# A change to a kernel

A Trainium2 kernel in raw Bass. Each change is traced through the code before it is run; then its result is given, and at the end why.

## The inputs

The reference program's inputs, by name, type and shape:

~~~text
x: float32 [3125, 64]
src: int32 [100000]
dst: int32 [100000]
edge_attr_32: float32 [100000, 32]
L1_gnn_We: float32 [32, 64]
L1_gnn_be: float32 [64]
L1_gnn_W1: float32 [64, 64]
L1_gnn_b1: float32 [64]
L1_gnn_gamma: float32 [64]
L1_gnn_beta: float32 [64]
L1_gnn_W2: float32 [64, 64]
L1_gnn_b2: float32 [64]
L2_gnn_W: float32 [64, 64]
L2_gnn_b: float32 [64]
L2_gnn_Wr: float32 [64, 64]
L2_gnn_br: float32 [64]
L3_gnn_W: float32 [64, 256]
L3_gnn_att_src: float32 [1, 4, 64]
L3_gnn_att_dst: float32 [1, 4, 64]
L3_gnn_bias: float32 [64]
~~~

## The kernel

This version passes the check below. Parts that the changes do not touch are left out, as marked.

~~~python
from contextlib import ExitStack
import concourse.bass as bass
from concourse import mybir
ALU = mybir.AluOpType
ACT = mybir.ActivationFunctionType
AX = mybir.AxisListType.X
F32 = mybir.dt.float32
F16 = mybir.dt.float16
BF16 = mybir.dt.bfloat16
I32 = mybir.dt.int32
P = 128
LO = 2048.0
# ... lines 13 to 15 left out
    def add(self, ins):
        ins.then_inc(self.sem, 1)
        self.n += 1
        return ins
    def here(self):
        self.eng.wait_ge(self.sem, self.base + self.n)
# ... lines 22 to 26 left out
def gnn_kernel(nc, x, dst, edges, We, be, W1, b1, gamma, beta, W2, b2, Wl, bl, Wr, br, Wg, att_s, att_d, bias_g, out):
    N, D = out.shape
    E = dst.shape[0]
    DE = edges.shape[1] - 2
    T = -(-N // P)
# ... lines 32 to 43 left out
    H = att_s.shape[1]
    TP = T * P
    BL = [(t, min(4, T - t)) for t in range(0, T, 4)]
    NB = len(BL)
    HOPS = 10
# ... lines 49 to 54 stand in the diff
    STT_FIRST = (8, 18)
    STT_LAST = (20,)
    STT = ((9, 20), (8, 17), (8, 17), (8, 18), (8, 15, 20))
    SPLIT_LAST = (1, 5, 16, 19, 22)
    SPLIT = ((2, 13, 20, 22), (1, 4, 7, 10, 13, 16, 19, 22), (1, 4, 7, 10, 13, 16, 19, 22), (1, 4, 7, 10, 13, 16, 19, 22), (1, 7, 19))
    NG = 5
    NT = T // NG
    BANKS = ((0, 3, 2, 4, 5), (1, 0, 3, 2, 4), (5, 1, 0, 3, 2), (4, 5, 1, 0, 2), (3, 4, 5, 1, 2))
# ... lines 63 to 65 left out
    SEED = float(0x5F3759DF)
# ... lines 67 to 69 left out
    NODES = ((0, 6), (2, 11), (6, 13), (9, 13))
    WIDE = [(T * (b_ - a_) + 1) // 2 * 2 for a_, b_ in NODES]
    OK = [sum(WIDE[:k]) for k in range(K + 1)]
    UNITS = ((0, 3), (3, 7), (7, WG))
    U = 4
    LAG = 3
    NU = len(UNITS)
    GE = 125
# ... lines 78 to 84 stand in the diff
    with ExitStack() as ctx:
        def sb(name, shape, dt):
            return ctx.enter_context(nc.sbuf_tensor(name, shape, dt))
        def ps(name, shape, dt=F32):
            return ctx.enter_context(nc.psum_tensor(name, shape, dt))
        def sem(name):
            return ctx.enter_context(nc.semaphore(name))
        C = sb("C", [P, T, TP], F16)
        eaT = sb("eaT", [P, TP], F32)
        spare = sb("spare", [P, NG * P // 2], F32)
        ident = spare[:, P:2 * P]
        ident16 = spare[:, 2 * P:NG * P // 2].bitcast(F16)
        row64 = sb("row64", [S1, 1], F32)
        eps_c = sb("eps_c", [P, 1], F32)
        wts = sb("wts", [P, 6 * D], F32)
        weS = wts[0:S1, 0:D]
        w1 = wts[:, D:2 * D]
        w2 = wts[0:S1, 2 * D:3 * D]
        vecs = sb("vecs", [D, 3], F32)
        wlr = wts[0:D, 3 * D:5 * D]
        wlrT = wts[:, 5 * D:6 * D]
        cold = sb("cold", [P, GS + H + 12 * T + 3 * D], F32)
        wg = cold[:, 0:H * D].rearrange("p (h d) -> p h d", h=H)
        wa = cold[:, H * D:GS + H].rearrange("p (e h) -> p e h", e=2)
        nrm = cold[:, GS + H:GS + H + 12 * T].rearrange("p (a t) -> p a t", t=T)
        biases = cold[:, GS + H + 12 * T:].rearrange("p (a d) -> p a d", d=D)
        starts_row = nrm[0:1].rearrange("p a t -> p (a t)")[:, 0:256].bitcast(I32)
        small = sb("small", [P, 64], F32)
        mv = sb("mv", [P, NG, 2], F32)
        onesP = sb("onesP", [P, 1], F32)
        one16 = sb("one16", [P, 1], BF16)
        chk = sb("chk", [P, 3], F32)
        chk1 = sb("chk1", [1, 8], F32)
        flag = sb("flag", [1, 2], I32)
        sd = sb("sd", [P, NG], F32)
# ... lines 120 to 147 left out
        xs = sb("xs", [P, T, D], F32)
# ... lines 149 to 158 left out
            bst = lb("bst", [D, NB, 6], F32)
            bnv = lb("bnv", [D, 8], F32)
        F = sb("F", [P, T, 4 * S1], F16)
        FN = sb("FN", [P, T, 2 * S1], F16)
# ... lines 163 to 176 stand in the diff
        E2 = ex[:].rearrange("p (a b) h t -> p a b h t", b=2)[:, :, 0]
        Vx1 = sb("Vx1", [P, NT, 2, S1], F32)
        acc = xs
        xT = eaT[:, 0:TP // 2].bitcast(F16)
        VW = 2 * NT * S1
        Vx = (eaT[:, TP // 2:TP // 2 + VW].rearrange("p (t e c) -> p t e c", e=2, t=NT), Vx1[:])
# ... lines 183 to 189 left out
        wsq = z[:].rearrange("p s n c -> p (s n c)")[:, 2 * H * D:2 * H * D + GS + H]
        w32 = zT[:].rearrange("p s c -> p (s c)")[:, 0:GS + H]
        w16 = zT[:].rearrange("p s c -> p (s c)")[:, 2 * P * 2:2 * P * 2 + (GS + H) // 2].bitcast(F16)
        l16 = zT[:].rearrange("p s c -> p (s c)")[:, 3 * P * 2:3 * P * 2 + (GS + H) // 2].bitcast(F16)
        amax = sb("amax", [P, 2, 2 * H], F32)
        Cs = C[:].rearrange("p t j -> p (t j)")
# ... lines 196 to 215 left out
        g_tabs = gb(T * GS, F32).rearrange("p (t c) -> p t c", c=GS)
        g_tabd = gb(T * 2 * H, F32).rearrange("p (t c) -> p t c", c=2 * H)
        g_rs = gb(GS, F32)
# ... lines 219 to 233 left out
        ts_d = nc.dram_tensor("ts_d", (TP, GS), F32).ap()
        td_d = nc.dram_tensor("td_d", (TP, 2 * H), F32).ap()
        bank = ps("bank", [P, 8, 512])
# ... lines 237 to 284 left out
        def steps(h, b, t):
            return sum(by_act(h_, b_, t_) for h_ in range(H) for b_ in range(NG) for t_ in range(T) if (h_, b_, t_) <= (h, b, t))
        def lines(a_, z_):
            return bass.AP(dst.tensor, dst.offset + a_ * RC * ROW - ROW, [[RC * ROW, z_ - a_], [1, (RC + 1) * ROW]])
# ... lines 289 to 292 left out
        APART = {}
        for h_ in range(H):
            for b_ in range(NG):
                for t_ in range(T):
                    if apart(h_, b_, t_):
                        APART[h_, b_, t_] = len(APART)
        def unit_of(mi):
            return mi // (NG * T), mi // T % NG, mi % T
# ... lines 301 to 310 left out
        def pairs_of(t0):
            return F[:, t0:t0 + NT, :].rearrange("p t (e l c) -> p (t e) l c", e=2, l=2)
# ... lines 313 to 401 left out
        s_post = sem("s_post")
# ... lines 403 to 407 left out
        s_c2 = sem("s_c2")
        s_ring = sem("s_ring")
# ... lines 410 to 414 left out
        s_rowsout = sem("s_rowsout")
# ... lines 416 to 424 left out
        s_fhi = sem("s_fhi")
# ... lines 426 to 443 left out
        def _(sp):
# ... lines 445 to 465 left out
            for o_, i_ in ((w2[0:D, :], W2),
                           (w2[D:S1, :], b2[None, :]), (wlr[:, 0:D], Wl), (wlr[:, D:2 * D], Wr), (wg[0:D], Wg.rearrange("k (h d) -> k h d", h=H)),
                           (wg[D:P], Wg.rearrange("k (h d) -> k h d", h=H)),
                           (biases[:, 0], bl[None, :].to_broadcast([P, D])), (biases[:, 1], br[None, :].to_broadcast([P, D])),
                           (biases[:, 2], bias_g[None, :].to_broadcast([P, D]))):
# ... lines 471 to 479 left out
            for e, a_ in enumerate((att_s, att_d)):
                sp.dma_start(att[:, e], a_.to_broadcast([P, H, D])).then_inc(s_att, 16)
# ... lines 482 to 495 left out
                    sp.wait_ge(g_tab, kk * 16 + 16)
                    sp.sem_inc(g_pad, 1)
                    chunks(kk + 1)
            for kk in range(13):
                general_hop(kk, kk % 2)
            sp.wait_ge(s_minusrow, 1)
            sp.dma_start(minus_dram.rearrange("h (t p) -> (h t) p", p=P), minus_row[:]).then_inc(s_rowsout, 16)
            sp.wait_ge(s_flag3, 1)
            dense3 = sp.value_load(flag[0:1, 1:2], min_val=0, max_val=1)
            with sp.If(dense3 == 0):
                sp.wait_ge(g_tabs_r, 1)
                sp.dma_start(ts_d.rearrange("(t p) c -> p t c", p=P), g_tabs).then_inc(g_tab3, 16)
                sp.wait_ge(g_tab3, 16)
                with sp.Fori(0, GC) as ch:
                    sp.wait_ge(g_done3, ch + 1)
                    sp.dma_start(g_raw[0:GE, :], edges[bass.ds(ch * GE, GE), :]).then_inc(g_load3, 16)
                sp.wait_ge(g_tabd_r, 1)
                sp.dma_start(td_d.rearrange("(t p) c -> p t c", p=P), g_tabd).then_inc(g_tab3, 16)
                sp.wait_ge(g_tab3, 32)
                with sp.Fori(0, H) as h:
                    with sp.Fori(0, GC) as ch:
                        sp.wait_ge(g_done3, h * GC + (ch + (GC + 1)))
                        sp.dma_start(g_raw[0:GE, :], edges[bass.ds(ch * GE, GE), :]).then_inc(g_load3, 16)
            with sp.Else():
                sp.wait_ge(s_rowsout, 16)
                for blk in range(1, H * NG):
                    if blk >= 2:
                        sp.wait_ge(s_M, (blk - 1) * T)
                    else:
                        sp.wait_ge(s_whl, 1)
                    b_ = blk % NG
                    sp.dma_start(nadS[blk % 2], minus_dram[blk // NG:blk // NG + 1, b_ * NG * P:(b_ + 1) * NG * P].to_broadcast([P, NG * P])).then_inc(s_nadl[blk % 2], 16)
            for b in range(NG):
                t0 = b * NT
                sp.wait_ge(s_fin, b + 1)
                if b == NG - 1:
                    sp.dma_start(out[t0 * P:(t0 + FRONT) * P, :].rearrange("(t p) d -> p t d", p=P), acc[:, t0:t0 + FRONT, :]).then_inc(s_out, 16)
                    sp.wait_ge(s_end, 1)
                    sp.dma_start(out[(t0 + FRONT) * P:(T - 1) * P, :].rearrange("(t p) d -> p t d", p=P), acc[:, t0 + FRONT:T - 1, :]).then_inc(s_out, 16)
                    sp.wait_ge(s_end, 2)
                    sp.dma_start(out[(T - 1) * P:N, :], acc[0:LAST, T - 1, :]).then_inc(s_out, 16)
                else:
                    sp.dma_start(out[t0 * P:(t0 + NT) * P, :].rearrange("(t p) d -> p t d", p=P), acc[:, t0:t0 + NT, :]).then_inc(s_out, 16)
            sp.wait_ge(s_out, 16 * (NG + 2))
        @block.gpsimd
        def _(pool):
# ... lines 542 to 556 left out
            pool.memset(C[:, :, NW:TP], 0.0).then_inc(s_iota, 1)
# ... lines 558 to 561 left out
            def side(kk, b):
# ... lines 563 to 565 left out
                pool.tensor_tensor(xc[:, b % 2, 0:n, :], xs[:, t0:t0 + n, :], nrm[:, 3, t0:t0 + n, None].to_broadcast([P, n, D]), ALU.mult).then_inc(s_xc, 1)
# ... lines 567 to 598 left out
            for b, (t0, n) in enumerate(BL):
# ... lines 600 to 606 left out
                pool.tensor_tensor(xc[:, b % 2, 0:n, :], xs[:, t0:t0 + n, :], biases[:, 0:1, :].to_broadcast([P, n, D]), ALU.add).then_inc(s_g, 1)
                pool.wait_ge(s_g, b + 2)
                pool.tensor_tensor(xc[:, b % 2, 0:n, :], xc[:, b % 2, 0:n, :], biases[:, 1:2, :].to_broadcast([P, n, D]), ALU.add).then_inc(s_xc, 1)
# ... lines 610 to 632 left out
        def _(act):
# ... lines 634 to 636 left out
            act.activation(small[0:1, 59:60], onesP[0:1, :], ACT.Copy)
# ... lines 638 to 647 left out
            def positions(i, k):
                par = k % 2
                act.wait_ge(s_ki, i * 2 + (k + 1))
                act.activation(pl2[:, par], ki[:, 1, :, :, None].to_broadcast([P, WG, K, 2]), ACT.Copy).then_inc(s_pl, 1)
            def high_attrs(i, k, u):
                w0, w1_ = HALVES[u]
                act.wait_ge(s_raw[k % 2], i * (16 * WG) + 16 * WG * (k // 2 + 1))
                act.activation(eahl[:, w0 * K:w1_ * K, 0:DE], attrs(k % 2, w0, w1_), ACT.Copy).then_inc(s_hi, 1)
            def low_attrs(i, k, u):
                w0, w1_ = HALVES[u]
                act.wait_ge(s_dif, i * 4 + (k * 2 + u + 1))
                act.activation(eahl[:, w0 * K:w1_ * K, DE:2 * DE], attrs(k % 2, w0, w1_), ACT.Copy, scale=LO).then_inc(s_lo, 1)
            def evict(i, par, w):
                wi = i * (2 * WG) + (par * WG + w)
                act.wait_ge(s_ohused, wi + (AGO + 1))
                act.activation(C[:, :, bass.ds(wi * W, W)], pk[w % RING][:, 0:KEY].rearrange("p (j t) -> p t j", t=T), ACT.Copy).then_inc(s_evict, 1)
            def edge_part(g):
                act.activation(eaT[0:D, bass.ds(g * (WG * W), WG * W)], bank[0:D, 6, 0:WG * W], ACT.Copy).then_inc(s_mev, 1)
            def build_group(i, par, more, before_it=True):
                for w in range(WG):
# ... lines 668 to 680 left out
                    if w == 4 and not before_it:
                        act.wait_ge(s_wet, 1)
                        act.activation(weT[:], bank[0:D, 6, 0:S1], ACT.Copy).then_inc(s_weT, 1)
                    if w == 8 and not before_it:
                        act.wait_ge(s_ew, 1)
                        act.activation(weS[:], bank[0:S1, 6, P:P + D], ACT.Copy).then_inc(s_weS, 1)
                act.activation(eaT[0:S1, bass.ds((i * 2 + par) * (WG * W), WG * W)], pea[par][0:65, 0:WG * W], ACT.Copy).then_inc(s_eaev, 1)
# ... lines 688 to 692 left out
            act.activation(w1[D:P, :], w1[D:P, :], ACT.Copy, scale=1.0 / LO).then_inc(s_wes, 1)
            act.activation(weS[DE:2 * DE, :], weS[DE:2 * DE, :], ACT.Copy, scale=1.0 / LO).then_inc(s_wes, 1)
# ... lines 695 to 701 left out
            def low(kk, b, extra=0):
# ... lines 703 to 713 left out
                act.activation(plo[:, b % 2, 0:n, :], bank[:, b, 0:n * 2 * D].rearrange("p (t c) -> p t c", c=2 * D)[:, :, D:2 * D], ACT.Copy, scale=1.0 / LO).then_inc(s_plo, 1)
# ... lines 715 to 733 left out
            def l1_turned(b):
# ... lines 735 to 738 left out
                act.activation(zT[:, b % 2, 0:n * P], bank[:, b, 0:n * P], ACT.Copy).then_inc(s_at, 1)
# ... lines 740 to 745 left out
            def relu(b):
                t0, n = BL[b]
                act.activation(eaT[0:D, t0 * P:(t0 + n) * P], eaT[0:D, t0 * P:(t0 + n) * P], ACT.Relu, bias=bnv[:, 5:6], scale=bnv[:, 4:5]).then_inc(s_relu, 1)
# ... lines 749 to 752 left out
            def applied(b):
                t0, n = BL[b]
                act.wait_ge(s_rs, b + 1)
                for j in range(n):
                    last = act.activation(xs[:, t0 + j, :], sum2(b)[:, j, :], ACT.Identity, bias=shift2(b)[:, j:j + 1], scale=inv2(b)[:, j:j + 1])
# ... lines 758 to 769 left out
            def l2_take(b):
                n = BL[b][1]
                act.wait_ge(s_m7, b + 1)
                act.activation(zT[:, b % 2, 0:n * P], bank[:, 7, 0:n * P], ACT.Copy).then_inc(s_oT, 1)
            def high_x(b):
                t0, n = BL[b]
                act.wait_ge(s_x3, b + 1)
                act.activation(V[:, b % 2, 0:n, :], xs[:, t0:t0 + n, :], ACT.Copy, scale=LO).then_inc(s_xh, 1)
                act.activation(GH[:, 1, t0:t0 + n, 0:D], xs[:, t0:t0 + n, :], ACT.Copy).then_inc(s_xh, 1)
            def turned(b):
                t0, n = BL[b]
                act.wait_ge(s_xt, b + 1)
                act.activation(xT[:, t0 * P:(t0 + n) * P], bank[:, b, 0:n * P], ACT.Copy).then_inc(s_xT, 1)
            def high_f(h, g):
                gi = h * NG + g
                t0 = g * NT
# ... lines 786 to 792 stand in the diff
            for b in range(NB + 4):
                if b < NB:
                    low(12, b)
                if 1 <= b <= NB:
# ... lines 797 to 807 left out
            act.activation(ex[:], ex[:], ACT.Exp, scale=1.0 / XS).then_inc(s_exp, 1)
# ... lines 809 to 811 left out
            dense3 = act.value_load(flag[0:1, 1:2], min_val=0, max_val=1)
            with act.If(dense3 == 1):
                def take(h, b):
                    act.wait_ge(s_Mu, unit(h, b, T - 1) + 1)
# ... lines 816 to 822 stand in the diff
                        if blk:
                            act.wait_ge(s_nadl[blk % 2], 16 * ((blk + 1) // 2))
                        else:
                            act.wait_ge(s_nads, 1)
                        for t in range(T):
                            mi = unit(h, b, t)
# ... lines 829 to 836 left out
                            if by_act(h, b, t):
                                if mi >= RB:
                                    act.wait_ge(s_Mu, mi - RB + 1)
                                    if unit_of(mi - RB) in APART:
                                        act.wait_ge(s_N, APART[unit_of(mi - RB)] + 1)
                                act.activation(Mr[:, mi % RB, :], nadS[blk % 2], ACT.Sigmoid, bias=steep[:, h, t:t + 1], scale=-STEEP / XS).then_inc(s_step, 1)
                act.activation(small[0:1, 63:64], onesP[0:1, :], ACT.Sqrt)
                act.wait_ge(s_post, H * NG - 1)
# ... lines 845 to 851 stand in the diff
                act.wait_ge(s_rs, NB + 1)
                for j in range(FRONT):
                    t = (NG - 1) * NT + j
                    last = act.activation(acc[:, t, :], acc[:, t, :], ACT.Identity, bias=small[:, 40 + j:41 + j], scale=small[:, 32 + j:33 + j])
# ... lines 856 to 866 left out
        def _(v):
# ... lines 868 to 870 left out
            c.add(v.memset(jump[:, :, ROW:ROW + 1], float(ROW)))
            for k in range(8):
                c.here()
                c.add(v.tensor_scalar(bound[:, 2 ** k:2 ** (k + 1)], bound[:, 0:2 ** k], float(W * 2 ** k), None, ALU.add))
# ... lines 875 to 883 left out
            v.tensor_tensor(jump[:, :, 0:ROW], own_rows[:, 1:], own_rows[:, 0:RC], ALU.subtract).then_inc(s_jump, 1)
# ... lines 885 to 887 left out
            for b in range(2):
# ... lines 889 to 894 left out
                v.tensor_scalar(starts_row[:, b * P:(b + 1) * P], bank[0:1, b, 0:P], -float(ROW), 0.0, ALU.add, ALU.max).then_inc(s_startrow, 1)
            v.wait_ge(s_iota, 7)
            def pairs(ap, n):
                return ap.rearrange("p (n e) -> p n e", e=2)[:, None, :, :].to_broadcast([P, n, ap.shape[1] // 2, 2])
            def along(one_hots, ramp, values):
                n = ramp.shape[1]
                v_ = values.rearrange("p w k -> p (w k)").rearrange("p (m e) -> p m e", e=2)[:, None, :, :].to_broadcast([P, n, NC // 2, 2])
                return v.tensor_tensor(one_hots.rearrange("p n (m e) -> p n m e", e=2), ramp[:, :, None, :].to_broadcast([P, n, NC // 2, 2]), v_, ALU.is_equal)
            def keys(i, k, step):
# ... lines 904 to 906 left out
                if step == 0:
# ... lines 908 to 912 left out
                    c.add(v.tensor_tensor(dl16[:], edge[:, :, :, 1], woff[:], ALU.subtract))
                    v.tensor_scalar(ki[:, 1], edge[:, :, :, 0], 127, None, ALU.bitwise_and).then_inc(s_ki, 1)
                else:
                    v.wait_ge(s_kt, i * 2 + (k + 1))
                    c.add(v.scalar_tensor_tensor(key2[:, par], dl16[:, :, :, None].to_broadcast([P, WG, K, 2]), float(T), ki[:, 0, :, :, None].to_broadcast([P, WG, K, 2]), ALU.mult, ALU.add))
                    c.add(v.tensor_scalar(woff[:], woff[:], float(W * WG), None, ALU.add))
# ... lines 919 to 921 left out
            def rest(i, k, u):
                w0, w1_ = HALVES[u]
                v.wait_ge(s_hi, i * 4 + (k * 2 + u + 1))
                v.tensor_tensor(attrs(k % 2, w0, w1_), attrs(k % 2, w0, w1_), eahl[:, w0 * K:w1_ * K, 0:DE], ALU.subtract).then_inc(s_dif, 1)
            def build_unit(i, par, u):
# ... lines 927 to 930 left out
                for k in range(K):
                    half = WIDE[k] // 2
                    v.tensor_tensor(ohk[:, o:o + n, OK[k]:OK[k + 1]].rearrange("p w (n e) -> p w n e", e=2), pairs(iota_key[:, OK[k]:OK[k + 1]], n),
                                    key2[:, par, w0:w1_, k, None, :].to_broadcast([P, n, half, 2]), ALU.is_equal)
                v.tensor_tensor(ohp[:, o:o + n].rearrange("p w k (n e) -> p (w k) n e", e=2), pairs(iota_p[:], n * K),
                                pl2[:, par, w0:w1_].rearrange("p w k e -> p (w k) e")[:, :, None, :].to_broadcast([P, n * K, P // 2, 2]), ALU.is_equal).then_inc(s_oh, 1)
# ... lines 937 to 958 left out
            def norms():
                c.add(v.reciprocal(nrm[:, 4:6, :], nrm[:, 0:2, :]))
                c.here()
                c.add(v.tensor_scalar(nrm[:, 7, :], nrm[:, 4, :], LO, None, ALU.mult))
            def more_norms():
# ... lines 964 to 966 left out
                c.add(v.tensor_scalar(nrm[:, 9, :], nd, LO, None, ALU.mult))
                c.here()
                c.add(v.tensor_scalar(nrm[:, 2, :], nrm[:, 6, :], 0.9 * LO, None, ALU.mult))
                c.add(v.tensor_tensor(nrm[:, 10, :], nrm[:, 9, :], nd, ALU.mult))
                c.add(v.tensor_scalar(nrm[:, 3, :], ns, 0.1 * LO, None, ALU.mult))
                c.here()
            def cols(row, t0, n):
                return nrm[:, row, t0:t0 + n, None].to_broadcast([P, n, D])
            def split(src, par, t0, n, shows=True):
                c.here()
                c.add(v.tensor_scalar(GH[:, par, t0:t0 + n, 0:D], src, 1.0 / LO, None, ALU.mult))
# ... lines 978 to 996 left out
            v.tensor_reduce(chk[:, 2:3], sent, AX, ALU.add).then_inc(s_degacc, 1)
# ... lines 998 to 1001 left out
            c.add(v.tensor_reduce(chk[:, 0:1], bank[:, 7, 0:T], AX, ALU.add))
# ... lines 1003 to 1005 left out
            v.tensor_reduce(chk[:, 1:2], small[:, 0:T], AX, ALU.add).then_inc(s_chk, 1)
# ... lines 1007 to 1009 left out
            c.add(v.tensor_scalar(chk1[:, 0:1], bank[0:1, 7, 256:257], float(E), None, ALU.is_equal))
            c.add(v.tensor_scalar(chk1[:, 1:2], bank[0:1, 7, 257:258], 0.0, None, ALU.is_equal))
            c.add(v.tensor_scalar(chk1[:, 3:4], bank[0:1, 7, 258:259], float(E), None, ALU.is_equal))
            c.here()
            c.add(v.tensor_tensor(chk1[:, 4:5], chk1[:, 0:1], chk1[:, 1:2], ALU.mult))
            c.here()
            c.add(v.tensor_tensor(chk1[:, 2:3], chk1[:, 4:5], chk1[:, 3:4], ALU.mult))
            c.here()
            v.tensor_copy(flag[:, 0:1], chk1[:, 2:3]).then_inc(s_flag, 1)
# ... lines 1019 to 1028 left out
            with v.If(dense == 0):
                v.wait_ge(g_cst, 5)
                with v.Fori(0, GC) as ch:
# ... lines 1032 to 1037 left out
                    v.tensor_tensor(g_tmp[0:GE, :], ea_, g_ea[0:GE, 0:DE], ALU.subtract).then_inc(g_vA, 1)
                    v.tensor_scalar(g_ohs[0:GE, :], g_iota[0:GE, :], g_sd[0:GE, 0:1], None, ALU.is_equal).then_inc(g_vA, 1)
                    v.wait_ge(g_vA, ch * 6 + 5)
                    v.tensor_scalar(g_ea[0:GE, DE:2 * DE], g_tmp[0:GE, :], LO, None, ALU.mult).then_inc(g_vA, 1)
# ... lines 1042 to 1096 left out
            def weights(step):
                if step == 0:
# ... lines 1099 to 1103 left out
                    c.add(v.memset(part[D:P, 0:1], 1.0 / LO))
                    c.add(v.memset(part[D:P, 1:2], 0.0))
                    c.here()
                    c.add(v.tensor_reduce(wa, att[:], AX, ALU.add))
# ... lines 1108 to 1110 left out
                    v.tensor_tensor(wsq[:, H * D:GS + H], wa_, wa_, ALU.mult).then_inc(s_wsq, 1)
                elif step == 1:
                    c.add(v.tensor_scalar(w32[:, 0:H * D], wg.rearrange("p h d -> p (h d)"), XS, None, ALU.mult))
                    c.add(v.tensor_scalar(w32[:, H * D:GS + H], wa.rearrange("p e h -> p (e h)"), XS, None, ALU.mult))
# ... lines 1115 to 1117 left out
                    c.add(v.tensor_tensor(l16, w32, w16, ALU.subtract))
                    c.add(v.tensor_scalar(whl[:, 0, :], w16, part[:, 0:1], None, ALU.mult))
                    c.here()
                    c.add(v.tensor_scalar(whl[:, 1, :], l16, part[:, 1:2], None, ALU.mult))
                elif step == 2:
                    c.here()
                    v.tensor_scalar(nad_w[:], whl[:, :, GS:GS + 1].to_broadcast([P, 2, P]), -1.0, None, ALU.mult).then_inc(s_whl, 1)
                else:
                    v.wait_ge(s_wsqs, 1)
                    c.add(v.tensor_reduce(wmax[:], bank[0:1, 7, 0:GS + H], AX, ALU.max))
                    c.add(v.tensor_copy(wlrT[:], bank[:, 7, 3 * P:3 * P + D]))
            v.sem_inc(s_xcu, 2)
            general_hop(0)
            for b in range(NB):
                l0_block(0, b, 1)
                if 1 <= b <= 4:
                    weights(b - 1)
# ... lines 1135 to 1139 left out
            def norm(m, y, n, o):
# ... lines 1141 to 1153 left out
                for j in range(n):
                    last = v.tensor_scalar(o[:, j, :], y[:, j, :], mv[:, j, 0:1], small[:, 32 + j:33 + j], ALU.subtract, ALU.mult)
# ... lines 1156 to 1158 left out
            for b, (t0, n) in enumerate(BL):
# ... lines 1160 to 1166 left out
                c.add(v.tensor_scalar(V[:, b % 2, 0:n, :], xb, LO, None, ALU.mult))
# ... lines 1168 to 1183 left out
            v.tensor_tensor(bnv[:, 5:6], vecs[:, 2:3], bnv[:, 6:7], ALU.subtract).then_inc(s_bn, 1)
# ... lines 1185 to 1226 left out
            def low_x(b):
                t0, n = BL[b]
                v.wait_ge(s_xh, 2 * b + 2)
                v.scalar_tensor_tensor(GH[:, 1, t0:t0 + n, D:2 * D], GH[:, 1, t0:t0 + n, 0:D], -LO, V[:, b % 2, 0:n, :], ALU.mult, ALU.add).then_inc(s_xl, 1)
            v.wait_ge(s_cst, 3)
            v.memset(own16, XS ** 0.5).then_inc(s_own, 1)
            for b in range(NB + 3):
                if b < NB:
# ... lines 1235 to 1239 left out
                    own = bass.AP(C[:].tensor, C[:].offset + t0 * (TP + P), [list(C[:].ap[0]), [TP + P, n], [1, P]])
                    v.tensor_tensor(own, own, ident16[:, None, :].to_broadcast([P, n, P]), ALU.add).then_inc(s_self, 1)
# ... lines 1242 to 1255 left out
            c.add(v.tensor_reduce(amax[:, 0, 0:H], asad[:, 0], AX, ALU.max))
            c.add(v.tensor_reduce(amax[:, 0, H:2 * H], asad[:, 0], AX, ALU.min))
# ... lines 1258 to 1260 left out
            c.add(v.tensor_scalar(steep[:], asad[:, 0], STEEP / XS, None, ALU.mult))
            v.wait_ge(s_A, 1)
            Ab = amax[:, 1, 0:H, None].to_broadcast([P, H, T])
            c.add(v.tensor_tensor(ex[:, 0], asad[:, 0], Ab, ALU.subtract))
            c.add(v.tensor_tensor(ex[:, 1], asad[:, 1], Ab, ALU.add))
            c.add(v.tensor_tensor(chk1[:, 0:H], amax[0:1, 1, 0:H], amax[0:1, 1, H:2 * H], ALU.add))
            c.here()
            c.add(v.tensor_scalar(ex[:, 2:4], ex[:, 0:2], 0.2, None, ALU.mult))
            c.add(v.tensor_reduce(chk1[:, 4:5], chk1[:, 0:H], AX, ALU.max))
            c.here()
            c.add(v.tensor_tensor(mx, ex[:, 1], ex[:, 3], ALU.max))
            c.add(v.tensor_scalar(chk1[:, 6:7], chk1[:, 4:5], WIDEST * XS, None, ALU.is_le))
# ... lines 1273 to 1279 stand in the diff
            c.add(v.tensor_tensor(chk1[:, 4:5], chk1[:, 5:6], flag[:, 0:1], ALU.mult))
# ... lines 1281 to 1288 stand in the diff
                t0 = g * NT
                v.wait_ge(s_xw, gi + 1)
                if gi >= 2:
                    v.wait_ge(s_F, gi - 1)
                v.tensor_tensor(Vx[gi % 2], pxw[:, :, None, :].to_broadcast([P, NT, 2, S1]),
                                E2[:, :, h, t0:t0 + NT].rearrange("p e t -> p t e")[:, :, :, None].to_broadcast([P, NT, 2, S1]), ALU.mult).then_inc(s_vx, 1)
# ... lines 1295 to 1298 left out
            dense3 = v.value_load(flag[0:1, 1:2], min_val=0, max_val=1)
            main, c = c, Count(v, s_v3)
            with v.If(dense3 == 1):
                def low_f(h, g):
# ... lines 1303 to 1328 stand in the diff
                        v.wait_ge(s_post, (H - 1) * NG + b + 1)
                        for j in range(NT):
                            c.add(v.bn_stats(small[:, 6 * j:6 * j + 6], acc[:, t0 + j, :]))
                    elif step == 1:
# ... lines 1333 to 1348 left out
                    else:
                        c.here()
                        for j in range(NT):
                            last = v.tensor_scalar(acc[:, t0 + j, :], acc[:, t0 + j, :], mv[:, j, 0:1], nw[:, 2, j:j + 1], ALU.subtract, ALU.mult)
# ... lines 1353 to 1355 left out
                def complement(h, b, t):
                    ni = APART[h, b, t]
                    v.wait_ge(s_M, unit(h, b, t) + 1)
                    if ni >= RN:
                        v.wait_ge(s_Nu, ni - RN + 1)
                    v.tensor_tensor(Nr[ni % RN], Mr[:, unit(h, b, t) % RB, :], C[:, t, b * NT * P:(b + 1) * NT * P], ALU.subtract).then_inc(s_N, 1)
# ... lines 1362 to 1364 left out
                for h in range(H):
                    for b in range(NG):
                        blk = h * NG + b
                        for t in range(T):
                            mi = unit(h, b, t)
# ... lines 1370 to 1390 left out
                            if h == 0 and b == 0 and t == 14:
                                c.add(v.tensor_tensor(acc[:], acc[:], biases[:, 2:3, :].to_broadcast([P, T, D]), ALU.add))
                            if h == H - 1 and b >= 1 and t in (8, 10, 12, 14, 16, 18):
                                final(b - 1, (t - 8) // 2)
                            if by_act(h, b, t):
                                v.wait_ge(s_step, steps(h, b, t))
                                v.tensor_tensor(Mr[:, mi % RB, :], Mr[:, mi % RB, :], C[:, t, b * NT * P:(b + 1) * NT * P], ALU.mult).then_inc(s_M, 1)
                            else:
# ... lines 1399 to 1402 left out
                                if mi >= RB:
                                    v.wait_ge(s_Mu, mi - RB + 1)
                                    if unit_of(mi - RB) in APART:
                                        v.wait_ge(s_N, APART[unit_of(mi - RB)] + 1)
                                v.scalar_tensor_tensor(Mr[:, mi % RB, :], nadS[blk % 2], asad[:, 0, h, t:t + 1], C[:, t, b * NT * P:(b + 1) * NT * P], ALU.is_lt, ALU.mult).then_inc(s_M, 1)
                            if t and apart(h, b, t - 1):
                                complement(h, b, t - 1)
# ... lines 1410 to 1421 stand in the diff
                def added(a_, z_):
# ... lines 1423 to 1429 stand in the diff
                        c.add(v.bn_stats(small[:, 6 * j:6 * j + 6], acc[:, (NG - 1) * NT + j, :]))
                    c.here()
                    for j in range(a_, z_):
                        last = v.bn_aggr(mv[:, j, :], small[:, 6 * j:6 * j + 6])
                        if j < z_ - 1:
                            c.add(last)
                    last.then_inc(s_var, 1)
                def inverse(a_, z_, m):
                    v.wait_ge(s_var, m)
                    v.wait_ge(s_sd, m)
                    c.add(v.reciprocal(small[:, 32 + a_:32 + z_], sd[:, a_:z_]))
# ... lines 1441 to 1457 left out
                for j in range(FRONT, NT):
                    t = (NG - 1) * NT + j
                    v.tensor_scalar(acc[:, t, :], acc[:, t, :], mv[:, j, 0:1], small[:, 32 + j:33 + j], ALU.subtract, ALU.mult).then_inc(s_end, 1)
            with v.Else():
                v.wait_ge(g_cst3, 5)
                v.wait_ge(s_nads, 1)
                v.wait_ge(s_fhi, 1)
                x_ = Count(v, g_vX)
                for t in range(T):
# ... lines 1467 to 1469 left out
                    x_.add(v.tensor_copy(asad[:].rearrange("p e h t -> p (e h) t")[:, :, t], bank[:, t % 2, H * D:GS + H]))
# ... lines 1471 to 1475 left out
                v.tensor_copy(g_tabs[:, :, H * D:GS], asad[:, 0].rearrange("p h t -> p t h")).then_inc(g_tabs_r, 1)
                x_.here()
                with v.Fori(0, GC) as ch:
# ... lines 1479 to 1485 left out
                    with v.Fori(0, T) as t:
# ... lines 1487 to 1489 left out
                        v.tensor_tensor(g_val, g_R, g_pen[:, None, :].to_broadcast([P, H, GE]), ALU.add).then_inc(g_vM, 1)
                        v.wait_ge(g_vM, ch * (4 * T) + (t * 4 + 3))
                        v.tensor_reduce(g_mx, g_val, AX, ALU.max).then_inc(g_vM, 1)
# ... lines 1493 to 1499 left out
                y_.add(v.tensor_tensor(g_ws[:, 1], g_tabs[:, :, H * D:GS], ad_, ALU.add))
# ... lines 1501 to 1504 left out
                v.tensor_tensor(g_ws[:, 1], g_ws[:, 2], g_tabd[:, :, 0:H], ALU.subtract).then_inc(g_wa, 1)
                v.sem_inc(g_tabd_r, 1)
                y_.add(v.tensor_tensor(acc[:], acc[:], biases[:, 2:3, :].to_broadcast([P, T, D]), ALU.add))
# ... lines 1508 to 1511 left out
                with v.Fori(0, H) as h:
                    with v.Fori(0, GC) as ch:
# ... lines 1514 to 1519 left out
                        v.tensor_tensor(g_w[0:GE, 0:H], g_rs[0:GE, H * D:GS], g_rd[0:GE, H:2 * H], ALU.add).then_inc(g_vT, 1)
# ... lines 1521 to 1523 left out
                        v.tensor_tensor(g_w[0:GE, 2 * H:3 * H], g_w[0:GE, H:2 * H], g_rd[0:GE, 0:H], ALU.subtract).then_inc(g_wa, 1)
# ... lines 1525 to 1532 left out
                    for q_ in range(4):
                        a_, z_ = 7 * q_, min(7 * q_ + 7, T)
                        v.tensor_copy(g_num[:, a_:z_, :], bank[:, q_, 0:(z_ - a_) * S1].rearrange("p (t c) -> p t c", c=S1)).then_inc(g_acc, 1)
                    w_ = g_ws[:, 2, :, bass.ds(h, 1)]
                    v.tensor_tensor(g_t2, g_tabs[:, :, bass.ds(h * D, D)], w_.to_broadcast([P, T, D]), ALU.mult).then_inc(g_acc, 1)
# ... lines 1538 to 1541 left out
                    v.tensor_scalar(g_num[:, :, D:S1], g_num[:, :, D:S1], 1e-16, float(H), ALU.add, ALU.mult).then_inc(g_acc, 1)
# ... lines 1543 to 1545 left out
                    v.tensor_tensor(g_num[:, :, 0:D], g_num[:, :, 0:D], g_t2[:, :, 0:1].to_broadcast([P, T, D]), ALU.mult).then_inc(g_acc, 1)
                    v.wait_ge(g_acc, k_ + 10)
                    v.tensor_tensor(acc[:], acc[:], g_num[:, :, 0:D], ALU.add).then_inc(g_acc, 1)
                    v.wait_ge(g_acc, k_ + 11)
                c = Count(v, g_vF)
                for b in range(NG):
                    norm(3 * NB + b, acc[:, b * NT:(b + 1) * NT, :], NT, acc[:, b * NT:(b + 1) * NT, :]).then_inc(*((s_fin, 1) if b < NG - 1 else (s_end, 2)))
# ... lines 1553 to 1555 left out
        def _(pe):
# ... lines 1557 to 1583 left out
            def window(i, par, w, first):
# ... lines 1585 to 1592 left out
                for q_, (k, j0, j1) in enumerate(PART):
                    a_ = OK[k] + T * (j0 - NODES[k][0])
# ... lines 1595 to 1738 left out
            def dense_hop(kk, par, after):
                for b, (t0, n) in enumerate(BL):
# ... lines 1741 to 1775 left out
                    for lo_, hi_ in ((0, early), (early, T)):
# ... lines 1777 to 1780 left out
                        for jj in range(n):
                            for t in range(lo_, hi_):
                                last = pe.matmul(bank[:, b, jj * 2 * D:(jj + 1) * 2 * D], C[:, t, (t0 + jj) * P:(t0 + jj + 1) * P], GH[:, par, t, :],
# ... lines 1784 to 1787 left out
            def squares(b):
                if b == 3:
                    pe.wait_ge(s_wsq, 1)
                    pe.matmul(bank[0:1, 7, 0:GS + H], onesP[0:D, :], wsq[0:D, :], start=True, stop=False)
# ... lines 1792 to 1838 left out
            def scores(b):
                t0, n = BL[b]
                pe.wait_ge(s_xT, b + 1)
                for t in range(t0, t0 + n):
                    for e in range(2):
                        last = pe.matmul(pas[:, t * 2 * H:(t + 1) * 2 * H], xT[:, t * P:(t + 1) * P], whl[:, e, H * D:GS + H], start=t == 0 and e == 0, stop=t == T - 1 and e == 1)
                return last
            def xw(h, g):
                gi = h * NG + g
                if gi:
                    pe.wait_ge(s_vx, gi)
# ... lines 1850 to 1854 left out
            def nad():
                for a_, z_ in ((0, 4 * P), (4 * P, NG * P)):
                    for e in range(2):
                        last = pe.matmul(pnad0[:, a_:z_], nad_w[:, e, :], xT[:, a_:z_], start=e == 0, stop=e == 1)
# ... lines 1859 to 1874 left out
            last.then_inc(s_asad, 1)
            pe.wait_ge(s_am, 1)
            pe.matmul(bank[0:H * T, 1, 0:P], minus_d[:].rearrange("p h t -> p (h t)"), ident, start=True, stop=True).then_inc(s_nad, 1)
            pe.wait_ge(s_flag3, 1)
# ... lines 1879 to 1887 stand in the diff
                    for b in range(NG):
                        t0 = b * NT
                        blk = h * NG + b
                        ahead = T if b else EARLY if h else 0
# ... lines 1892 to 1896 left out
                        for j in range(lead):
                            if before(h, b, j):
                                pe.wait_ge(s_ring, before(h, b, j))
                            dense_t = [t for t in range(ahead) if not apart(h, b, t)]
                            for t in dense_t:
                                plain(BANKS[b][j], t0 + j, t, t == dense_t[0])
                            for t in sooner(h, b) if j == 0 else ():
                                mi = unit(h, b, t)
                                pe.wait_ge(s_M, mi + 1)
                                if t == 0:
                                    masked(BANKS[b][0], mi, 0, t, 0, 2 * S1, False)
                                    masked(BANKS[b][0], mi, 0, t, 2 * S1, 4 * S1, False)
                                else:
                                    masked(BANKS[b][0], mi, 0, t, 0, 4 * S1, False)
                        last_block = (h, b) == (H - 1, NG - 1)
                        for t in range(T - LATE if last_block else T):
                            mi = unit(h, b, t)
# ... lines 1914 to 1923 left out
                            if t == 0:
                                for j in range(lead, NT):
                                    if before(h, b, j):
                                        pe.wait_ge(s_ring, before(h, b, j))
                            elif not apart(h, b, t):
                                for j in range(0 if t >= ahead else lead, NT):
                                    plain(BANKS[b][j], t0 + j, t, False)
                            pe.wait_ge(s_M, mi + 1)
                            for j in range(1 if t in sooner(h, b) else 0, NT):
                                k = BANKS[b][j]
                                if apart(h, b, t):
                                    last = masked(k, mi, j, t, 0, 2 * S1, t == 0 and j >= lead)
                                elif t == 0 and j < lead:
                                    masked(k, mi, j, t, 0, 2 * S1, False)
                                    last = masked(k, mi, j, t, 2 * S1, 4 * S1, False)
                                elif t == 0:
                                    last = masked(k, mi, j, t, 0, 4 * S1, True)
                                    plain(k, t0 + j, t, False)
                                else:
                                    last = masked(k, mi, j, t, 0, 4 * S1, False)
                            last.then_inc(s_Mu, 1)
                            if t and apart(h, b, t - 1):
# ... lines 1946 to 1952 stand in the diff
                                for t in range(T - LATE, T):
                                    if j == 0:
                                        pe.wait_ge(s_M, unit(h, b, t) + 1)
                                    if j >= lead:
                                        plain(BANKS[b][j], t0 + j, t, False)
                                    last = masked(BANKS[b][j], unit(h, b, t), j, t, 0, 4 * S1, False)
                                last.then_inc(s_Mu, 1)
            with pe.Else():
                pe.wait_ge(s_nads, 1)
                pe.wait_ge(s_vx, 1)
                for t in range(T):
# ... lines 1964 to 1968 left out
                    pe.matmul(bank[:, t % 2, H * D:GS + H], eaT[0:D, t * P:(t + 1) * P], wa[0:D].rearrange("k e h -> k (e h)"), start=False, stop=True).then_inc(g_xw, 1)
# ... lines 1970 to 1973 left out
                with pe.Fori(0, GC) as ch:
                    pe.wait_ge(g_gaths, ch * 16 + 16)
                    pe.wait_ge(g_R_r, ch + 1)
                    for h in range(H):
                        pe.matmul(bank[:, 0, h * GE:(h + 1) * GE], g_rs[0:GE, H * D + h:H * D + h + 1].to_broadcast([GE, P]), ident[0:GE, 0:GE], start=h == 0, stop=h == H - 1)
                    pe.matmul(bank[:, 1, 0:GE], g_sd[0:GE, 1:2].to_broadcast([GE, P]), ident[0:GE, 0:GE], start=True, stop=True).then_inc(g_Rp, 1)
# ... lines 1980 to 2007 left out
    after = _np.zeros((512, packed["edges"].shape[1]), packed["edges"].dtype)
# ... lines 2009 to 2021 left out
~~~

## The check

Each version is built for the chip and then run in the instruction-level simulator with its race detector on. The run must end, and the outputs must be finite and agree with the reference within bounds. A version can fail by a data race, a semaphore race, a deadlock, NaN or inf, wrong values, a read of memory that it has not written, or a refusal by the build. The simulator fills memory that was never written with NaN and refuses most reads of bytes that still belong to an earlier tile.

## Change 1, to the kernel above

~~~diff
--- before.py
+++ after.py
@@ -49,6 +49,7 @@
     EPS = 1e-5
     LAST = N - (T - 1) * P
     XS = 256.0
+    FS = 16.0
     S1 = D + 1
     RB = 6
     RN = 2
@@ -78,7 +79,8 @@
     GC = E // GE
     BIG = 3e38
     GS = H * D + H
-    WIDEST = 16.0
+    WIDEST = 12.0
+    HEAVIEST = 3.5
     STEEP = 2.0 ** 40
     MOST = 255.0
     DONE = (G - 1) * WG * W // P
@@ -163,14 +165,13 @@
         Mr = sb("Mr", [P, RB, NG * P], F16)
         Nr1 = sb("Nr1", [P, NG * P], F16)
         Nr = (Nr1[:], spare[:].bitcast(F16))
-        r1 = sb("r1", [P, NG, 2 * S1], F32)
+        r1 = sb("r1", [P, NG, S1], F32)
         whl = sb("whl", [P, 2, GS + H], F16)
         nad_w = sb("nad_w", [P, 2, P], F16)
         minus_d = sb("minus_d", [P, H, T], F32)
         minus_row = sb("minus_row", [H * T, P], F32)
         part = sb("part", [P, 2], F32)
         wmax = sb("wmax", [1, 1], F32)
-        q = wts[:, 0:NG * S1].rearrange("p (n c) -> p n c", c=S1)
         rd = sb("rd", [P, NG], F32)
         asad = sb("asad", [P, 2, H, T], F32)
         ex = sb("ex", [P, 4, H, T], F32)
@@ -786,7 +787,7 @@
                 act.wait_ge(s_vx, gi + 1)
                 if h:
                     act.wait_ge(s_Mu, unit(h - 1, NG - 1, t0 + NT - 1) + 1)
-                act.activation(pairs_of(t0)[:, :, 0, :], Vx[gi % 2].rearrange("p t e c -> p (t e) c"), ACT.Copy, scale=1.0 / LO).then_inc(s_fhi, 1)
+                act.activation(pairs_of(t0)[:, :, 0, :], Vx[gi % 2].rearrange("p t e c -> p (t e) c"), ACT.Copy).then_inc(s_fhi, 1)
             def copy_nad():
                 act.wait_ge(s_nad, 1)
                 act.activation(nadS[0], pnad0, ACT.Copy).then_inc(s_nads, 1)
@@ -816,7 +817,7 @@
                     act.wait_ge(s_post, h * NG + b)
                     for j in range(NT):
                         t = b * NT + j
-                        act.activation(r1[:, j], bank[:, BANKS[b][j], 0:2 * S1], ACT.Identity, scale=ex[:, 1, h, t:t + 1]).then_inc(s_c2, 1)
+                        act.activation(r1[:, j], bank[:, BANKS[b][j], 0:S1], ACT.Identity, scale=ex[:, 1, h, t:t + 1]).then_inc(s_c2, 1)
                 for h in range(H):
                     for b in range(NG):
                         blk = h * NG + b
@@ -845,7 +846,7 @@
                 for j in range(NT):
                     t = (NG - 1) * NT + j
                     act.wait_ge(s_Mu, unit(H - 1, NG - 1, T - LATE) + j + 1)
-                    act.activation(r1[:, j], bank[:, BANKS[NG - 1][j], 0:2 * S1], ACT.Identity, scale=ex[:, 1, H - 1, t:t + 1]).then_inc(s_c2, 1)
+                    act.activation(r1[:, j], bank[:, BANKS[NG - 1][j], 0:S1], ACT.Identity, scale=ex[:, 1, H - 1, t:t + 1]).then_inc(s_c2, 1)
                 for part_, (a_, z_) in enumerate(((0, FRONT), (FRONT, NT))):
                     act.wait_ge(s_var, 3 * NB + part_ + 1)
                     act.activation(sd[:, a_:z_], mv[:, a_:z_, 1], ACT.Sqrt, bias=eps_c[:]).then_inc(s_sd, 1)
@@ -1273,7 +1274,7 @@
             c.here()
             gd = ex[:].rearrange("p (a b) h t -> p a b (h t)", b=2)[:, :, 1]
             v.tensor_tensor(gd, gd, mx.rearrange("p h t -> p (h t)")[:, None, :].to_broadcast([P, 2, H * T]), ALU.subtract).then_inc(s_arg, 1)
-            c.add(v.tensor_scalar(chk1[:, 7:8], wmax[:], 900.0, None, ALU.is_le))
+            c.add(v.tensor_scalar(chk1[:, 7:8], wmax[:], HEAVIEST, None, ALU.is_le))
             c.here()
             c.add(v.tensor_tensor(chk1[:, 5:6], chk1[:, 6:7], chk1[:, 7:8], ALU.mult))
             c.here()
@@ -1281,8 +1282,8 @@
             c.here()
             v.tensor_copy(flag[:, 1:2], chk1[:, 4:5]).then_inc(s_flag3, 1)
             v.wait_ge(s_exp, 1)
-            c.add(v.tensor_scalar(E2[:, 0], E2[:, 0], LO, None, ALU.mult))
-            c.add(v.tensor_scalar(E2[:, 1], E2[:, 1], -LO, None, ALU.mult))
+            c.add(v.tensor_scalar(E2[:, 0], E2[:, 0], FS, None, ALU.mult))
+            c.add(v.tensor_scalar(E2[:, 1], E2[:, 1], -FS, None, ALU.mult))
             c.here()
             def scaled(h, g):
                 gi = h * NG + g
@@ -1303,26 +1304,24 @@
                     gi = h * NG + g
                     t0 = g * NT
                     v.wait_ge(s_fhi, gi + 1)
-                    c.add(v.scalar_tensor_tensor(pairs_of(t0)[:, :, 1, :], pairs_of(t0)[:, :, 0, :], -LO, Vx[gi % 2].rearrange("p t e c -> p (t e) c"), ALU.mult, ALU.add))
+                    c.add(v.tensor_tensor(pairs_of(t0)[:, :, 1, :], Vx[gi % 2].rearrange("p t e c -> p (t e) c"), pairs_of(t0)[:, :, 0, :], ALU.subtract))
                     c.here()
                     v.tensor_scalar(FN[:, t0:t0 + NT, :], F[:, t0:t0 + NT, 2 * S1:4 * S1], -1.0, None, ALU.mult).then_inc(s_F, 1)
                 def evicted(h, b):
                     for j in range(NT):
                         t = b * NT + j
                         v.wait_ge(s_c2, TURN[h, b, j] + 1)
-                        v.scalar_tensor_tensor(r1[:, j], bank[:, BANKS[b][j], 2 * S1:4 * S1], ex[:, 3, h, t:t + 1], r1[:, j], ALU.mult, ALU.add).then_inc(s_ring, 1)
+                        v.scalar_tensor_tensor(r1[:, j], bank[:, BANKS[b][j], S1:2 * S1], ex[:, 3, h, t:t + 1], r1[:, j], ALU.mult, ALU.add).then_inc(s_ring, 1)
                 def post(h, b):
                     t0 = b * NT
                     v.wait_ge(s_ring, TURN[h, b, NT - 1] + 1)
-                    c.add(v.scalar_tensor_tensor(q, r1[:, :, S1:2 * S1], 1.0 / LO, r1[:, :, 0:S1], ALU.mult, ALU.add))
-                    c.here()
-                    c.add(v.tensor_scalar(rd[:], q[:, :, D], 1e-16 * XS, float(H), ALU.add, ALU.mult))
+                    c.add(v.tensor_scalar(rd[:], r1[:, :, D], 1e-16 * XS * FS, float(H), ALU.add, ALU.mult))
                     c.here()
                     c.add(v.reciprocal(rd[:], rd[:]))
                     c.here()
-                    c.add(v.tensor_tensor(q[:, :, 0:D], q[:, :, 0:D], rd[:, :, None].to_broadcast([P, NT, D]), ALU.mult))
+                    c.add(v.tensor_tensor(r1[:, :, 0:D], r1[:, :, 0:D], rd[:, :, None].to_broadcast([P, NT, D]), ALU.mult))
                     c.here()
-                    v.tensor_tensor(acc[:, t0:t0 + NT, :], acc[:, t0:t0 + NT, :], q[:, :, 0:D], ALU.add).then_inc(s_post, 1)
+                    v.tensor_tensor(acc[:, t0:t0 + NT, :], acc[:, t0:t0 + NT, :], r1[:, :, 0:D], ALU.add).then_inc(s_post, 1)
                 def final(b, step):
                     t0 = b * NT
                     if step == 0:
@@ -1410,12 +1409,10 @@
                 def tile_in(j):
                     t = (NG - 1) * NT + j
                     v.wait_ge(s_c2, TURN[H - 1, NG - 1, j] + 1)
-                    v.scalar_tensor_tensor(r1[:, j], bank[:, BANKS[NG - 1][j], 2 * S1:4 * S1], ex[:, 3, H - 1, t:t + 1], r1[:, j], ALU.mult, ALU.add).then_inc(s_ring, 1)
+                    v.scalar_tensor_tensor(r1[:, j], bank[:, BANKS[NG - 1][j], S1:2 * S1], ex[:, 3, H - 1, t:t + 1], r1[:, j], ALU.mult, ALU.add).then_inc(s_ring, 1)
                 def joined(a_, z_):
                     v.wait_ge(s_ring, TURN[H - 1, NG - 1, z_ - 1] + 1)
-                    c.add(v.scalar_tensor_tensor(q[:, a_:z_], r1[:, a_:z_, S1:2 * S1], 1.0 / LO, r1[:, a_:z_, 0:S1], ALU.mult, ALU.add))
-                    c.here()
-                    c.add(v.tensor_scalar(rd[:, a_:z_], q[:, a_:z_, D], 1e-16 * XS, float(H), ALU.add, ALU.mult))
+                    c.add(v.tensor_scalar(rd[:, a_:z_], r1[:, a_:z_, D], 1e-16 * XS * FS, float(H), ALU.add, ALU.mult))
                 def shares(a_, z_):
                     c.here()
                     c.add(v.reciprocal(rd[:, a_:z_], rd[:, a_:z_]))
@@ -1423,7 +1420,7 @@
                     c.here()
                     for j in range(a_, z_):
                         t = (NG - 1) * NT + j
-                        c.add(v.scalar_tensor_tensor(acc[:, t, :], q[:, j, 0:D], rd[:, j:j + 1], acc[:, t, :], ALU.mult, ALU.add))
+                        c.add(v.scalar_tensor_tensor(acc[:, t, :], r1[:, j, 0:D], rd[:, j:j + 1], acc[:, t, :], ALU.mult, ALU.add))
                 def moments(a_, z_):
                     c.here()
                     for j in range(a_, z_):
@@ -1879,9 +1876,13 @@
             dense3 = pe.value_load(flag[0:1, 1:2], min_val=0, max_val=1)
             with pe.If(dense3 == 1):
                 def plain(k, t_, t, start):
-                    pe.matmul(bank[:, k, 2 * S1:4 * S1], C[:, t, t_ * P:(t_ + 1) * P], FN[:, t, :], start=start, stop=False)
+                    for l in range(2):
+                        pe.matmul(bank[:, k, S1:2 * S1], C[:, t, t_ * P:(t_ + 1) * P], FN[:, t, l * S1:(l + 1) * S1], start=start and l == 0, stop=False)
                 def masked(k, mi, j, t, a_, z_, start):
-                    return pe.matmul(bank[:, k, a_:z_], Mr[:, mi % RB, j * P:(j + 1) * P], F[:, t, a_:z_], start=start, stop=t == T - 1)
+                    into = bank[:, k, a_ // 2:z_ // 2].rearrange("p (e c) -> p e c", c=S1)
+                    for l in range(2):
+                        last = pe.matmul(into, Mr[:, mi % RB, j * P:(j + 1) * P], F[:, t, a_:z_].rearrange("p (e l c) -> p e l c", l=2, c=S1)[:, :, l, :], start=start and l == 0, stop=t == T - 1 and l == 1)
+                    return last
                 xw(0, 1)
                 pe.wait_ge(s_self, NB)
                 for h in range(H):
@@ -1946,7 +1947,8 @@
                                 ni = APART[h, b, t - 1]
                                 pe.wait_ge(s_N, ni + 1)
                                 for j in range(NT):
-                                    last = pe.matmul(bank[:, BANKS[b][j], 2 * S1:4 * S1], Nr[ni % RN][:, j * P:(j + 1) * P], F[:, t - 1, 2 * S1:4 * S1], start=False, stop=False)
+                                    for l in range(2):
+                                        last = pe.matmul(bank[:, BANKS[b][j], S1:2 * S1], Nr[ni % RN][:, j * P:(j + 1) * P], F[:, t - 1, (2 + l) * S1:(3 + l) * S1], start=False, stop=False)
                                 last.then_inc(s_Nu, 1)
                         if last_block:
                             for j in range(NT):
~~~

### Trace

1. The hunks in order.
 - Constants: FS=16 is new; WIDEST goes from 16 to 12; HEAVIEST=3.5 is new.
 - Buffers: `r1` shrinks from [P,NG,2*S1] to [P,NG,S1]; `q`, a view of `wts`, is removed.
 - ACT `high_f`: loses its 1/LO scale; writes the l=0 slots of `F`.
 - ACT `take` and the last-block take: read bank columns 0:S1 instead of 0:2*S1.
 - DVE flag: the limit 900 becomes HEAVIEST; E2 is scaled by FS and -FS instead of LO and -LO.
 - DVE `low_f`: low is now Vx minus high.
 - DVE `evicted`, `post`, `tile_in`, `joined`, `added`: columns S1:2*S1, with `r1` in place of `q`.
 - PE `plain`, `masked` and the complement matmuls: two matmuls (l=0,1) into one column range.

2. Scales. Before, Vx carried XS*LO, high was Vx/LO and low was Vx - LO*high, so a second accumulator was needed with weight 1/LO. Now Vx carries XS*FS, high is fp16(Vx), and low is the remainder at the same scale. High plus low may therefore share an accumulator. Numerator and denominator column D both carry XS*FS, and the guard becomes `1e-16 * XS * FS`. The ratio is unchanged. Sign: E2[:,1] is negative as before, and FN negates `F[:, t0:t0 + NT, 2 * S1:4 * S1]`, as before.

3. Can high overflow fp16? E2 selects ex[0] and ex[2], whose arguments are asad minus its bound and 0.2 times that, so each exponential is at most about 1. The flag bounds a squared column norm of the weights. With the old limit, 30 * 8 * 256 = 61440, taking a normalised row of 64 entries to have norm at most 8. Now sqrt(3.5) = 1.871, and 1.871 * 8 * 4096 is about 61300, below 65504. FS multiplies by 16 and the square limit falls by about 256 (900/256 = 3.516). The constants agree. If the data exceed the limit, flag[1] is 0 and the `Else` branches run on all engines; these use neither `r1` nor `F`'s low parts in the printed lines.

4. Is the low part too small for fp16? At the narrow end, e^-12 is 6.1e-6; times 4096 it is 0.025. The fp16 subnormal step is 6e-8, which is 2.4e-6 of that. The old limit of 16 would have given about 1.3e-4. WIDEST=12 covers the loss of the LO scale.

5. Shapes in `masked`. With S1=65 (D is 64), a_=0, z_=260: `into` is columns 0:130 as [P,2,65], and the moving slice (e l c) at l is [P,2,65] with steps 130 and 1. For 0:130, `into` is 0:65 with e=1; for 130:260 it is 65:130, fed from F's e=1 half. `plain` puts FN[0:65], then FN[65:130], into 65:130. 130 fp32 columns fit one bank. Odd fp16 starts are 2-byte aligned, which the Trainium skill's operand alignment rule allows.

6. Does the start flag erase a partial sum? The Trainium skill states that a first matmul clears the written bits of the whole bank in its quadrants, and that a matmul without the flag overwrites where a bit is clear and adds where it is set.
 - Fresh tile j>=lead, t=0, not apart: l=0 with start clears and writes 0:130; l=1 without start adds; `plain(...False)` adds on 65:130.
 - Tile j<lead: plain of `dense_t[0]`, l=0, clears the bank and writes 65:130; its l=1 adds. Then masked 0:2*S1 without start finds clear bits on 0:65 and overwrites, and l=1 adds. Masked 2*S1:4*S1 adds on 65:130.
 - Apart t=0, j>=lead: start covers 0:65. The complement later, at t=1, finds 65:130 clear, overwrites at l=0 and adds at l=1.
 - `start and l == 0` keeps the second matmul from clearing the first.

7. Stop flags: at t=T-1 only l=1 carries stop, and it is the later write to those columns, so the group is ended by its final write.

8. Semaphores on PE. `masked` returns its l=1 matmul, so `last.then_inc(s_Mu,1)` sits on the later one. The complement's `last` is the final j and l=1 before `s_Nu`. TensorE matmuls complete in program order by the Trainium skill, so l=0 is finished too. One increment per tile remains, so thresholds such as `mi - RB + 1` keep their meaning. Releasing Mr or Nr after l=1 is enough.

9. Does removing `q` open a race on `r1`? Formerly `q` let `r1` be free early; now `post` multiplies in place and its last op reads `r1`. ACT overwrites `r1` for block blk only after `act.wait_ge(s_post, h * NG + b)`, and s_post is raised by the final acc add, one per block. For blk=1 the threshold is 1, meaning block 0's add is finished. Blk=7 (h=1,b=2) needs 7. The last take follows `act.wait_ge(s_post, H * NG - 1)`. The read in the last op is covered.

10. Within `post`: the wait on `s_ring` for TURN of NT-1, plus 1, covers all five r1 writes. rd reads column D; `c.here()`; reciprocal; `c.here()`; the product writes 0:D only; `c.here()`; add. The removed `c.here()` ordered only the removed instruction's output. In the last block, `joined` waits for s_ring to z_-1, computes rd from r1, `shares` has `c.here()` before the reciprocal, and `added` has one before it reads rd.

11. Bank sharing between ACT and DVE: ACT reads bank j columns 0:65; DVE reads 65:130 of the same bank only after `s_c2` of TURN plus 1. In the last block ACT waits on `s_Mu` per j. Fresh writes to the bank wait on `s_ring` via `before`. The narrower columns change no bank.

12. `low_f`: `tensor_tensor` takes fp32 Vx and fp16 high, both SBUF from partition 0, output fp16; legal. The `s_fhi` wait precedes it, `c.here()` follows before FN reads. `high_f`'s waits are unchanged, and the doubled matmuls on each F tile all precede the same `s_Mu` increments they preceded as single ones. For a complement read of F issued after the s_Mu increment that `high_f` waits for, the ordering rests on unprinted placement; the change does not move it.

13. Other readers of `q` or of r1's upper half could lie in omitted lines; every printed use is converted. SBUF only shrinks: 5*65*4 = 1300 bytes per partition.

14. Weighing: scales, overflow limit, accumulate bits, returned instructions and r1's lifetime all close. The riskiest new access is the in-place use of `r1` until the end of `post`, closed by `act.wait_ge(s_post, h * NG + b)`. The remaining doubt is accuracy and the unprinted lines. The forecast is that the version passes.

Verdict before the run: it passes the check (chance of passing: 86 in 100).

### Result

The version failed with a semaphore race.

~~~text
SemaphoreRace: The program ends on core 0 but no engine of the core is ordered after these semaphore increments. Wait for each on core 0 before the program ends (a plain Pool drain also waits for Pool's own DMAs):
  semaphore $226 s_rowsout: SP (I-771) (incremented it to 16)
~~~

## Trying a fix

The message names one increment: s_rowsout, raised to 16 by SP's DMA into minus_dram. SP issues it before reading flag[0:1, 1:2], so it runs on either path. The only printed wait, `sp.wait_ge(s_rowsout, 16)`, stands in the `Else` of `sp.If(dense3 == 0)`. The increment is therefore left open only when dense3 is 0. The unchanged code passed, so its flag was 1. The change tightened two factors of that flag, WIDEST from 16 to 12 and 900.0 to HEAVIEST, 3.5. The inputs likely exceed one of them; which one, the message does not show. The fallback, correct to take beyond the limits, must also end ordered after that DMA. A wait in its own branch supplies this; loosening a limit would weaken an fp16 guard and leave the hole.

~~~diff
--- before.py
+++ after.py
@@ -505,4 +505,5 @@
             dense3 = sp.value_load(flag[0:1, 1:2], min_val=0, max_val=1)
             with sp.If(dense3 == 0):
+                sp.wait_ge(s_rowsout, 16)
                 sp.wait_ge(g_tabs_r, 1)
                 sp.dma_start(ts_d.rearrange("(t p) c -> p t c", p=P), g_tabs).then_inc(g_tab3, 16)
~~~

SP itself now waits for the full 16 on each branch, and the DMA's source wait on s_minusrow precedes the If, so the new wait cannot block for good. The message lists no other open increment. The remaining risk is that the fallback gives wrong values or holds a race that this message hid. The dense branch and its new scales would then stay untried on these inputs, but the guarded design remains whole. A pass is likely. Chance of passing: 83 in 100.

The patched version passed the check.

The run confirms that one wait in SP's `dense3 == 0` branch closes the race; the patched version was not run on a chip. The patch cures that fault. The added wait runs only where dense3 is 0, and it ended the message, so the inputs take the fallback, where the earlier text said only likely. The run does not show which limit turned the flag, and it leaves the reworked dense branch unproven. Another place to mend is the test of `wmax`, whose maximum over `0:GS + H` applies 3.5 to attention columns too; mending that would not supply the missing wait.

## Why change 1 failed

The rule comes from the message: some engine must be ordered after each DMA's increment before the program ends. Before the change the flag of 1 protected these lines, since it kept SP on the path with the wait.

Of the two tightened limits, `HEAVIEST` is the likelier to have failed: `wmax` is the maximum over `0:GS + H`, which includes the attention columns, yet 3.5 was derived for the feature columns that enter `F`. No run settles this.

Harm on a chip is unclear: the general path's printed lines do not read `minus_dram`.

The trace in hindsight. Step 3 went wrong. It said that with a flag of 0 "the `Else` branches run on all engines" and closed because they use neither `r1` nor `F`'s low parts. On SP the general path is `with sp.If(dense3 == 0)`, and the step never listed its waits: `g_tab3`, `g_done3`, `g_tabs_r` and `g_tabd_r` appear in the failing version, `s_rowsout` does not.

The step also weighed the limit only for the feature columns. The printed `v.tensor_reduce(wmax[:], bank[0:1, 7, 0:GS + H], AX, ALU.max)`, with the squares of wa in `wsq[:, H * D:GS + H]`, shows a limit about 257 times tighter (900/3.5) on attention columns as well. The input weights are not printed, so the flip itself could only be called a serious risk; the missing wait was plain.

The arithmetic of scales, the bank flags and the lifetime of `r1` in the other steps is not contradicted by either run, though neither run entered the lines inside the dense branch; the `E2` scaling stands before the branch. One detail of step 6 is wrong without harm: unless t=1 is itself apart, `masked` writes 65:130 at t=1 before the complement does, so the complement adds there and does not overwrite.

To carry over. When a change moves a threshold that selects a runtime branch, check every value the test covers, and trace the other branch on each engine, confirming that whichever side is taken, some engine is ordered after each DMA's increment before the program ends, those issued before the branch included. That wait may stand in each branch or after both.
